# Node stage: second layer norm's statistics moved from bn_stats/bn_aggr to running sums on Vector and Scalar, with new part lags and orders on four engines

A Trainium2 kernel in raw Bass, reviewed for correctness before it was run.

## The reference

~~~python
import numpy as np
import jax
import jax.numpy as jnp
def _softmax(x, axis=-1):
    return jax.nn.softmax(x, axis=axis)
def _gelu(x):
    return jax.nn.gelu(x, approximate=True)
def _silu(x):
    return jax.nn.silu(x)
def _sigmoid(x):
    return jax.nn.sigmoid(x)
def _layernorm(x, axis=-1, eps=1e-05):
    m = jnp.mean(x, axis=axis, keepdims=True)
    v = jnp.var(x, axis=axis, keepdims=True)
    return (x - m) / jnp.sqrt(v + eps)
def _scatter_add(tgt, idx, src, axis=0):
    return tgt.at[idx].add(src)
def _segment_sum(src, seg, n):
    return jax.ops.segment_sum(src, seg, n)
kernel_name = 'mk_gnn_resnorm_d1_gnn_r64_184bc8'
def setup_inputs(seed: int=0):
    np.random.seed(seed)
    _w = jnp.asarray
    def _rec_inputs():
        import jax
        import jax.numpy as jnp
        _gk = jax.random.key(seed)
        x = -0.0003713 + 1 * jax.random.normal(jax.random.fold_in(_gk, 1), (50000, 256), jnp.float32)
        src = jax.random.randint(jax.random.fold_in(_gk, 2), (25000,), 0, 50000, jnp.int32)
        dst = jnp.minimum((50000 * jax.random.uniform(jax.random.fold_in(_gk, 3), (25000,)) ** 2.0).astype(jnp.int32), 49999)
        _o = jnp.argsort(dst, stable=True)
        src = src[_o]
        dst = dst[_o]
        return (x, src, dst)
    x, src, dst = _rec_inputs()
    def _L0_gnn_setup():
        import jax, jax.numpy as jnp
        import numpy as np
        N = 50000
        E = 500000
        D = 256
        key = jax.random.key(seed)
        ks = jax.random.split(key, 12)
        s = 0.02
        x = jax.random.normal(ks[0], (N, D), dtype=jnp.float32)
        edge_index = jax.random.randint(ks[1], (2, E), 0, N, dtype=jnp.int64)
        W1 = jax.random.normal(ks[2], (D, 2 * D), dtype=jnp.float32) * s
        b1 = jax.random.normal(ks[3], (D,), dtype=jnp.float32) * s
        W2 = jax.random.normal(ks[4], (D, D), dtype=jnp.float32) * s
        b2 = jax.random.normal(ks[5], (D,), dtype=jnp.float32) * s
        w_ih = jax.random.normal(ks[6], (3 * D, D), dtype=jnp.float32) * s
        w_hh = jax.random.normal(ks[7], (3 * D, D), dtype=jnp.float32) * s
        b_ih = jax.random.normal(ks[8], (3 * D,), dtype=jnp.float32) * s
        b_hh = jax.random.normal(ks[9], (3 * D,), dtype=jnp.float32) * s
        gamma = jnp.ones((D,), dtype=jnp.float32)
        beta = jnp.zeros((D,), dtype=jnp.float32)
        return {'x': x, 'edge_index': edge_index, 'W1': W1, 'b1': b1, 'W2': W2, 'b2': b2, 'w_ih': w_ih, 'w_hh': w_hh, 'b_ih': b_ih, 'b_hh': b_hh, 'gamma': gamma, 'beta': beta}
    _L0_gnn_all = _L0_gnn_setup()
    _L0_gnn_in = {k: v for k, v in _L0_gnn_all.items() if k in ('W1', 'b1', 'W2', 'b2', 'w_ih', 'w_hh', 'b_ih', 'b_hh', 'gamma', 'beta')}
    del _L0_gnn_all
    return {'x': x, 'src': src, 'dst': dst, 'L0_gnn_W1': _L0_gnn_in['W1'], 'L0_gnn_b1': _L0_gnn_in['b1'], 'L0_gnn_W2': _L0_gnn_in['W2'], 'L0_gnn_b2': _L0_gnn_in['b2'], 'L0_gnn_w_ih': _L0_gnn_in['w_ih'], 'L0_gnn_w_hh': _L0_gnn_in['w_hh'], 'L0_gnn_b_ih': _L0_gnn_in['b_ih'], 'L0_gnn_b_hh': _L0_gnn_in['b_hh'], 'L0_gnn_gamma': _L0_gnn_in['gamma'], 'L0_gnn_beta': _L0_gnn_in['beta']}
def reference(x, src, dst, L0_gnn_W1, L0_gnn_b1, L0_gnn_W2, L0_gnn_b2, L0_gnn_w_ih, L0_gnn_w_hh, L0_gnn_b_ih, L0_gnn_b_hh, L0_gnn_gamma, L0_gnn_beta):
    import jax
    import jax.numpy as jnp
    def _L0_gnn_ref(x, edge_index, W1, b1, W2, b2, w_ih, w_hh, b_ih, b_hh, gamma, beta):
        import jax, jax.numpy as jnp
        import numpy as np
        N = 50000
        E = 500000
        D = 256
        n_nodes = x.shape[0]
        row, col = (edge_index[0], edge_index[1])
        h = jnp.concatenate([x[row], x[col]], axis=-1)
        msgs = jax.nn.silu(h @ W1.T + b1) @ W2.T + b2
        agg = jax.ops.segment_sum(msgs, row, num_segments=n_nodes)
        cnt = jax.ops.segment_sum(jnp.ones((row.shape[0], 1), x.dtype), row, num_segments=n_nodes)
        agg = agg / (cnt + 1e-08)
        gi = agg @ w_ih.T + b_ih
        gh = x @ w_hh.T + b_hh
        i_r, i_z, i_n = jnp.split(gi, 3, axis=-1)
        h_r, h_z, h_n = jnp.split(gh, 3, axis=-1)
        r = jax.nn.sigmoid(i_r + h_r)
        z = jax.nn.sigmoid(i_z + h_z)
        n = jnp.tanh(i_n + r * h_n)
        x_new = (1.0 - z) * n + z * x
        mu = jnp.mean(x_new, axis=-1, keepdims=True)
        var = jnp.var(x_new, axis=-1, keepdims=True)
        return gamma * (x_new - mu) / jnp.sqrt(var + 1e-05) + beta
    edge_index = jnp.stack([src, dst])
    x = _layernorm(x + _L0_gnn_ref(x, edge_index, L0_gnn_W1, L0_gnn_b1, L0_gnn_W2, L0_gnn_b2, L0_gnn_w_ih, L0_gnn_w_hh, L0_gnn_b_ih, L0_gnn_b_hh, L0_gnn_gamma, L0_gnn_beta), axis=-1)
    return x
_drawn_inputs = setup_inputs
def setup_inputs(seed=0):
    import zlib
    import numpy as np
    out = dict(_drawn_inputs(seed))
    spreads = {'L0_gnn_gamma': (1.0, 0.2), 'L0_gnn_beta': (0.0, 0.1)}
    factors = {'L0_gnn_W1': 7.12,
     'L0_gnn_b1': 8.0,
     'L0_gnn_W2': 6.92,
     'L0_gnn_b2': 8.0,
     'L0_gnn_w_ih': 6.696,
     'L0_gnn_b_ih': 5.35,
     'L0_gnn_b_hh': 8.0}
    for name, (base, spread) in spreads.items():
        noise = np.random.default_rng([zlib.crc32(name.encode()), seed]).standard_normal(out[name].shape)
        drawn = base * np.exp(spread * noise) if base else spread * noise
        out[name] = jnp.asarray(drawn.astype(out[name].dtype))
    for name, factor in factors.items():
        out[name] = (out[name] * factor).astype(out[name].dtype)
    return out
~~~

## The kernel before

This version passed the check below.

Parts that the change does not touch are left out, as marked.

~~~python
from contextlib import ExitStack
import numpy as np
import concourse.bass as bass
from concourse import mybir
P = 128
D = 256
KC = D // P
G3 = 3 * D
NODES = 50000
EDGES = 25000
BLOCKS = 392
PAIRS = BLOCKS // 2
NODES_PAD = BLOCKS * P
TILES = 196
EDGES_PAD = TILES * P
QUAD = 4
SPAN = QUAD * P
LAG = 2 * QUAD
QU = 4
TURNS = PAIRS // QU
XE = 4
EU = 4
LOC = G3
HALF = G3 + 4
ROW = 2 * HALF
SLOTS = P - 2
NEVER = -32000.0
MAX_LEVELS = 200
EMPTY = float(1 << 20)
T_LOW = 8
CODE_EXP = 127 + 10 - 24
EPS_LN = 1e-5
EPS_CNT = 1e-8
C_IDENT, C_LOWER, C_UPTO, C_IOTA = 0, P, 2 * P, 3 * P
C_BLOCK = 4 * P
C_CODE = C_BLOCK + BLOCKS
C_PART = C_CODE + TILES
C_SLOT = C_PART + 1
C_ALL = C_SLOT + P
# ... lines 40 to 52 left out
def gnn_layer(nc, x, xt, src, dst, w1t, b1, w2, b2, wiht, whht, bih, bhh, gamma, beta, consts, out):
    f32, f32r, i32 = mybir.dt.float32, mybir.dt.float32r, mybir.dt.int32
    fp16 = mybir.dt.float16
    ACT, ALU = mybir.ActivationFunctionType, mybir.AluOpType
    ctx = ExitStack()
    with ctx:
        def sb(name, shape, dt=f32, until=ctx):
            return until.enter_context(nc.sbuf_tensor(name, shape, dt))
        def sem(name):
            return ctx.enter_context(nc.semaphore(name))
        def sems(name, n):
            return [sem(f"{name}{i}") for i in range(n)]
        messages = nc.dram_tensor("messages", [EDGES_PAD, ROW], f32, kind="Internal").ap()
        sums = [nc.dram_tensor(f"sums{h}", [PAIRS * P, ROW], f32, kind="Internal").ap() for h in range(2)]
        counts = nc.dram_tensor("counts", [2, BLOCKS * P], f32, kind="Internal").ap()
# ... lines 68 to 115 left out
        c_hi, c_lo = sb("c_hi", [P, G3], f32r, until=setup), sb("c_lo", [P, G3], until=setup)
        setup.close()
        msg = sb("msg", [P, EU, ROW], f32r, until=early)
        early.close()
        xs, xts = sb("xs", [P, QU, 2 * D]), sb("xts", [P, QU, 2 * D])
        xb, xn = sb("xb", [P, QU, 2 * D]), sb("xn", [P, QU, 2 * D])
        mg = sb("mg", [P, QU, 2, ROW], f32r)
        oh = sb("oh", [P, QU, 2, P], f32r)
        rz = sb("rz", [P, 2, 2, 2 * D])
        rhn, npre = sb("rhn", [P, 2, 2, D]), sb("npre", [P, 2, 2 * D])
        nt, diff, zd, tg = (sb(n, [P, 2, 2 * D]) for n in ("nt", "diff", "zd", "tg"))
        st1, ag1 = sb("st1", [P, QU, 2, 6]), sb("ag1", [P, QU, 2, 2])
        st2, ag2 = sb("st2", [P, QU, 2, 6]), sb("ag2", [P, QU, 2, 2])
        ve1, ve2, rs1, rs2, nmr = (sb(n, [P, QU, 2]) for n in ("ve1", "ve2", "rs1", "rs2", "nmr"))
        uu, yy = sb("uu", [P, QU, 2 * D]), sb("yy", [P, QU, 2 * D])
        pn = [ctx.enter_context(nc.psum_tensor(f"banks{i}", [P, 2, 2, 512], f32)) for i in range(2)]
        pe_t, p_cum = pn[0][:, 0, 0, :], pn[0][:, 0, 1, :]
        p_tab, p_cnt = pn[0][:, 1, 0, :], pn[0][:, 1, 1, :]
        p_hid, p_g = pn[1][:, 0, :, :], pn[1][:, 1, :, :]
        ld_e, ld_c, ld_w1, ld_w = sem("ld_e"), sem("ld_c"), sem("ld_w1"), sem("ld_w")
        idx_ready, w1_hi, w1_ready = sem("idx_ready"), sem("w1_hi"), sem("w1_ready")
        b2_ready, wc_mm, wc_hi, wc_lo = sem("b2_ready"), sem("wc_mm"), sem("wc_hi"), sem("wc_lo")
        rb_mm, rb_cp, rb_step, rb_ready = sem("rb_mm"), sem("rb_cp"), sem("rb_step"), sem("rb_ready")
        cn_ready, cn_mm, cn_cp, cn_put = sem("cn_ready"), sem("cn_mm"), sem("cn_cp"), sem("cn_put")
        idx_now = sem("idx_now")
# ... lines 141 to 144 left out
        e_oh, e_cum, e_rank, e_one, e_tab = (sem(n) for n in ("e_oh", "e_cum", "e_rank", "e_one", "e_tab"))
        pool_passed, dve_passed, sp_passed = sem("pool_passed"), sem("dve_passed"), sem("sp_passed")
        t_step, tab_ready, rc_step, rc_ready = sem("t_step"), sem("tab_ready"), sem("rc_step"), sem("rc_ready")
        node_const, mg_zero = sem("node_const"), sem("mg_zero")
        lv_top, lv_row, lv_ready = sem("lv_top"), sem("lv_row"), sem("lv_ready")
        v_init, v_cn = sem("v_init"), sem("v_cn")
        v_zero, v_oh, v_tab, v_step, v_rows = (sem(n) for n in ("v_zero", "v_oh", "v_tab", "v_step", "v_rows"))
        v_idx, v_got, v_one, v_sum, v_prev = (sem(n) for n in ("v_idx", "v_got", "v_one", "v_sum", "v_prev"))
        v_acc, v_add, v_put, v_done = (sem(n) for n in ("v_acc", "v_add", "v_put", "v_done"))
        got_c = sems("got_c", QU)
        got_x, got_xt, got_m, n_stored = sems("got_x", QU), sems("got_xt", QU), sems("got_m", 2 * QU), sems("n_stored", QU)
        names = ("n_oh n_sg0 n_sg1 n_sc0 n_sc1 n_g0 n_g1 n_mm n_rz0 n_rz1 n_rhn n_npre n_tanh n_diff n_xb n_zd n_xn"
                 " n_s1 n_a1 n_v1 n_r1 n_tg n_u n_s2 n_a2 n_v2 n_r2 n_nmr n_y").split()
        S = {n: sem(n) for n in names}
        def need(eng, s, value):
            if not isinstance(value, int) or value > 0:
                eng.wait_ge(s, value)
        def need_apart(eng, passed, s, value):
            need(eng, s, value)
            eng.sem_inc(passed)
        def slot(g, u):
            return g * 8 + u
        def ago(g, u, k):
            return g + (u - k) // 8, (u - k) % 8
        def quad(g, u):
# ... lines 170 to 174 left out
        EDGE_SLOTS = TILES + LAG
        EDGE_HEAD = 12
        def edge_slots(eng, part, first=0):
            for n in range(first, EDGE_HEAD):
                part(n // 8, n % 8)
# ... lines 180 to 184 left out
        def nth(q, u):
            return (q if isinstance(q, int) else q - u) // QU + (0 if isinstance(q, int) else u // QU)
        def duo(q, u):
            return q // 2 + 1 if isinstance(q, int) else (q - u) // 2 + u // 2 + 1
        def node_turns(eng, parts, first, last):
            def step(q, u):
                for part, lag in parts:
# ... lines 192 to 203 left out
        W_LOADS = 12
        N_IDX = 16
        RB_STEPS = 9
        CHUNKS = ((0, P), (P, 2 * P), (2 * P, 3 * P), (3 * P, BLOCKS))
        @block.sync
        def _(sp):
# ... lines 210 to 246 left out
            with sp.If(n_levels > 1):
# ... lines 248 to 257 left out
                with sp.Fori(0, n_levels) as lv:
                    with sp.Fori(0, PAIRS) as q:
                        for h in range(2):
                            n = lv * BLOCKS + q * 2 + h
                            sp.dma_start(before[:, :].bitcast(f32), sums[h][bass.ds(q * P, P), :]).then_inc(v_prev, 16)
                            need_apart(sp, sp_passed, v_add, n + 1)
                            sp.dma_start(sums[h][bass.ds(q * P, P), :], put[:, :].bitcast(f32)).then_inc(v_put, 16)
                            need_apart(sp, sp_passed, v_put, n * 16 + 16 * (BLOCKS + 1))
                sp.sem_inc(v_done)
            x_pairs = x.rearrange("(r h) d -> r (h d)", h=2)
            out_pairs = out.rearrange("(r h) d -> r (h d)", h=2)
            def load_counts(q, u):
                need(sp, S["n_sg1"], q - QU + 1)
                sp.dma_start(oh[SLOTS:P, u, :, :].bitcast(f32),
                             counts[:, bass.ds(q * (2 * P), 2 * P)].rearrange("r (h l) -> r h l", h=2)).then_inc(got_c[u], 16)
            def load_x(q, u):
                need(sp, S["n_mm"], q - QU + 1)
                sp.dma_start(xts[:, u, :], xt[bass.ds(q * P, P), :]).then_inc(got_xt[u], 16)
                need(sp, S["n_diff"], q - QU + 1)
                need(sp, S["n_xb"], q - QU + 1)
                sp.dma_start(xs[:, u, :], x_pairs[bass.ds(q * P, P), :]).then_inc(got_x[u], 16)
            def store_y(q, u):
                sp.wait_ge(S["n_y"], q + 1)
                sp.dma_start(out_pairs[bass.ds(q * P, P), :], yy[:, u, :]).then_inc(n_stored[u], 16)
            sp.wait_ge(cn_put, 16 * len(CHUNKS))
            sp.wait_ge(tab_ready, 1)
            node_turns(sp, ((load_counts, 3), (load_x, 3), (store_y, -8)), first=-3, last=8)
            for s in range(QU):
                sp.wait_ge(n_stored[s], 16 * TURNS)
        def gather(dst_tile, table, rows, done, bound=None):
            nc.gpsimd.indirect_dma_start(
                out=dst_tile, out_offset=None, in_=rows,
                in_offset=bass.IndirectOffsetOnAxis(ap=table, axis=0),
                bounds_check=bound, oob_is_err=False).then_inc(done, 16)
        @block.gpsimd
        def _(pool):
            last_row = pool.to_reg(EDGES_PAD - 1)
            pool.wait_ge(ld_e, 32)
            def gather_edges(t0, turn_no, side):
                if not isinstance(turn_no, int) or turn_no >= 2:
                    for u in range(XE):
                        pool.wait_ge(got_dst[u], 16 * (turn_no - 1))
                nc.gpsimd.tensor_copy(src_now[:, side, :], srci[:, bass.ds(t0, XE)]).then_inc(idx_now, 1)
                nc.gpsimd.tensor_copy(dst_now[:, side, :], dsti[:, bass.ds(t0, XE)]).then_inc(idx_now, 1)
                pool.wait_ge(idx_now, 2 * turn_no + 2)
                for u in range(XE):
                    need_apart(pool, pool_passed, e_xt, t0 + (u - XE + 1))
                    gather(xsrc[:, u, :], src_now[:, side, u:u + 1], x, got_src[u])
                    gather(xdst[:, u, :], dst_now[:, side, u:u + 1], x, got_dst[u])
            E_TURNS = TILES // XE
            gather_edges(0, 0, 0)
            nc.gpsimd.memset(halves[:, :], -0.5).then_inc(node_const, 1)
            with pool.Fori(0, E_TURNS // 2) as g:
                for side in range(2):
                    gather_edges((g * 2 + (side + 1)) * XE, g * 2 + (side + 1), (side + 1) % 2)
            for u in range(EU):
                pool.wait_ge(e_stored[u], 16 * (TILES // EU))
            pool.wait_ge(tab_ready, 1)
            pool.wait_ge(mg_zero, 2 * QU)
            def node_stage(summed):
                def copy_rows(q, u):
                    need(pool, S["n_oh"], q - QU + 2)
                    nc.gpsimd.tensor_copy(rows_now[:, 2 * u:2 * u + 4], slot_row[:, bass.ds(2 * q, 4)])\
                        .then_inc(idx_now, 1)
                    pool.wait_ge(idx_now, 2 * E_TURNS + duo(q, u))
                def gather_rows(q, u):
                    if u % 2 == 0 and not summed:
                        copy_rows(q, u)
                    for h in range(2):
                        to = mg[:, u, h, :].bitcast(f32)
                        need_apart(pool, pool_passed, S[f"n_sg{h}"], q - QU + 1)
                        if summed:
                            nc.gpsimd.dma_start(to, sums[h][bass.ds(q * P, P), :])\
                                .then_inc(got_m[2 * u + h], 16)
                        else:
                            gather(to, rows_now[:, 2 * u + h:2 * u + h + 1], messages, got_m[2 * u + h], last_row)
                def add_beta(q, u):
                    need(pool, S["n_u"], q - QU + 1)
                    pool.wait_ge(got_x[u], 16 * (nth(q, u) + 1))
                    nc.gpsimd.tensor_tensor(out=xb[:, u, :], in0=xs[:, u, :], in1=betab[:, :], op=ALU.add)\
                        .then_inc(S["n_xb"], 1)
                def inv_std(q, u, var, ve, free, rs, done):
                    if u % 2 == 1:
                        pool.wait_ge(var, duo(q, u))
                        need(pool, free, q - QU + 1)
                        nc.gpsimd.tensor_tensor(
                            out=rs[:, u - 1:u + 1, :].rearrange("p q h -> p (q h)"),
                            in0=ve[:, u - 1:u + 1, :].rearrange("p q h -> p (q h)"),
                            in1=halves[:, :], op=ALU.pow).then_inc(done, 1)
                def inv_std1(q, u):
                    inv_std(q, u, S["n_v1"], ve1, S["n_u"], rs1, S["n_r1"])
                def inv_std2(q, u):
                    inv_std(q, u, S["n_v2"], ve2, S["n_y"], rs2, S["n_r2"])
                node_turns(pool, ((gather_rows, 4), (inv_std1, -2), (inv_std2, -5), (add_beta, -2)), first=-4, last=5)
            pool.wait_ge(ld_w, 16 * W_LOADS)
            pool.wait_ge(lv_ready, 1)
            n_levels = pool.value_load(levels[0:1, 0:1], min_val=1, max_val=MAX_LEVELS)
            with pool.If(n_levels > 1):
                with pool.Fori(0, n_levels) as lv:
                    with pool.Fori(0, BLOCKS) as b:
                        n = lv * BLOCKS + b
                        pool.wait_ge(v_rows, lv + 1)
                        pool.wait_ge(v_sum, n + 1)
                        nc.gpsimd.tensor_copy(rows_now[:, 0:1], slot_row[:, bass.ds(b, 1)]).then_inc(v_idx, 1)
                        need_apart(pool, pool_passed, v_idx, n + 1)
                        gather(mg[:, 0, 0, :].bitcast(f32), rows_now[:, 0:1], messages, v_got, last_row)
                pool.wait_ge(v_done, 1)
                pool.wait_ge(tab_ready, 2)
                node_stage(True)
            with pool.Else():
                node_stage(False)
        @block.scalar
        def _(act):
            act.wait_ge(ld_w1, 16)
            nc.scalar.activation(w1h[:, :, :], stage[:, :, :], ACT.Copy).then_inc(w1_hi, 1)
            act.wait_ge(ld_w, 16 * W_LOADS)
            def edge_hi(g, u):
                t, k = slot(g, u), quad(g, u)
                act.wait_ge(e_xt, t + 1)
                need(act, e_hid[1], k - 1)
                nc.scalar.activation(eh[:, u // QUAD, :, (u % QUAD) * P:(u % QUAD + 1) * P],
                                     pe_t.rearrange("p (c e) -> p c e", c=2 * KC), ACT.Copy).then_inc(e_hi, 1)
            def edge_silu(g, u):
                m = u % QUAD // 2
                g, u = ago(g, u, QUAD)
                k, side = quad(g, u), u // QUAD
                act.wait_ge(e_hid[m], k + 1)
                need(act, e_sl[m], k)
                nc.scalar.activation(sil[:, m, :], p_hid[:, m, :], ACT.Silu, bias=b1s[:, m:m + 1]).then_inc(e_sil[m], 1)
                need(act, e_g[1], k * QUAD - QUAD)
                nc.scalar.activation(silh[:, side, m, :], p_hid[:, m, :], ACT.Silu, bias=b1s[:, m:m + 1])\
                    .then_inc(e_sh[m], 1)
            def edge_message_hi(g, u, part):
                t = slot(g, u)
                n0, n1 = ((0, 2 * D), (2 * D, G3))[part]
                act.wait_ge(e_g[part], t + 1)
                need(act, e_stored[u % EU], 16 * quad(g, u))
                nc.scalar.activation(msg[:, u % EU, n0:n1], p_g[:, part, 0:n1 - n0], ACT.Copy).then_inc(e_gh[part], 1)
# ... lines 396 to 406 left out
            for i in range(KC):
                act.wait_ge(wc_mm, i + 1)
                for c, (n0, n1) in enumerate(((0, 2 * D), (2 * D, G3))):
                    nc.scalar.activation(wsh[:, i, n0:n1], (p_hid, p_g)[i][:, c, 0:n1 - n0], ACT.Copy).then_inc(wc_hi, 1)
            act.wait_ge(rb_mm, 1)
            nc.scalar.activation(bias_c[:, 0:2 * D], p_hid[:, 0, :], ACT.Copy).then_inc(rb_cp, 1)
            nc.scalar.activation(bias_c[:, 2 * D:G3], p_hid[:, 1, 0:D], ACT.Copy).then_inc(rb_cp, 1)
            nc.scalar.activation(bias_gate[:, 0:2 * D], p_g[:, 0, :], ACT.Copy).then_inc(rb_cp, 1)
            nc.scalar.activation(bias_gate[:, 2 * D:G3], p_g[:, 1, 0:D], ACT.Copy).then_inc(rb_cp, 1)
            nc.scalar.activation(b_hi[:, :], p_g[:, 1, D:2 * D], ACT.Copy).then_inc(rb_cp, 1)
            act.wait_ge(rb_ready, 1)
            edge_slots(act, edge_slot, first=QUAD)
            def gates(q, u, h):
                act.wait_ge(S[f"n_g{h}"], q + 1)
                need(act, S["n_zd"], q - 1)
                nc.scalar.activation(rz[:, u % 2, h, :], pn[u % 2][:, h, 0, :], ACT.Sigmoid).then_inc(S[f"n_rz{h}"], 1)
            def gates0(q, u):
                gates(q, u, 0)
            def gates1(q, u):
                gates(q, u, 1)
            def mean_scale(q, u):
                for h in range(2):
                    act.wait_ge(S[f"n_sg{h}"], q + 1)
                    sums_now = pn[u % 2][:, h, :, :].rearrange("p k n -> p (k n)")[:, 0:G3]
                    nc.scalar.activation(sums_now, sums_now, ACT.Copy, scale=rcount[:, bass.ds(q * 2 + h, 1)])\
                        .then_inc(S[f"n_sc{h}"], 1)
            def tanh(q, u):
                act.wait_ge(S["n_npre"], q + 1)
                need(act, S["n_xn"], q - 1)
                nc.scalar.activation(nt[:, u % 2, :], npre[:, u % 2, :], ACT.Tanh).then_inc(S["n_tanh"], 1)
            def last_norm(q, u):
                act.wait_ge(S["n_nmr"], duo(q, u))
                need(act, n_stored[u], 16 * nth(q, u))
                for h in range(2):
                    last = nc.scalar.activation(yy[:, u, h * D:(h + 1) * D], uu[:, u, h * D:(h + 1) * D],
                                                ACT.Identity, bias=nmr[:, u, h:h + 1], scale=rs2[:, u, h:h + 1])
                last.then_inc(S["n_y"], 1)
            for r in range(2):
                act.wait_ge(cn_mm, r + 1)
                nc.scalar.activation(count_rows[:, :, r, :], p_hid[:, r, :].rearrange("p (c l) -> p c l", l=P), ACT.Copy)\
                    .then_inc(cn_cp, 1)
            act.wait_ge(rc_ready, 1)
            node_turns(act, ((tanh, -1), (last_norm, -7), (gates0, 0), (mean_scale, 1), (gates1, 0)), first=-1, last=8)
        @block.vector
        def _(dve):
            dve.wait_ge(ld_e, 32)
            dve.wait_ge(ld_c, 16)
            nc.vector.tensor_copy(lower[:, :], cst[:, C_LOWER:C_LOWER + P]).then_inc(idx_ready, 1)
            nc.vector.tensor_copy(upto[:, :], cst[:, C_UPTO:C_UPTO + P]).then_inc(idx_ready, 1)
            nc.vector.tensor_copy(iota[:, :], cst[:, C_IOTA:C_IOTA + P]).then_inc(idx_ready, 1)
            nc.vector.tensor_copy(slots[:, :], cst[:, C_SLOT:C_SLOT + P]).then_inc(idx_ready, 1)
            nc.vector.tensor_copy(blocks[:, :], cst[:, C_BLOCK:C_BLOCK + BLOCKS]).then_inc(idx_ready, 1)
            nc.vector.tensor_scalar(iota1[:, :], cst[:, C_IOTA:C_IOTA + P], 1.0, None, ALU.add).then_inc(idx_ready, 1)
            nc.vector.tensor_scalar(pairi[:, :], srci[:, :], 8, None, ALU.arith_shift_right).then_inc(idx_ready, 1)
            nc.vector.tensor_scalar(parity[:, :], srci[:, :], 1, None, ALU.bitwise_and).then_inc(idx_ready, 1)
            nc.vector.tensor_scalar(place[:, :], srci[:, :], 1, None, ALU.arith_shift_right).then_inc(idx_ready, 1)
            nc.vector.memset(ones[:, :].bitcast(f32), 1.0).then_inc(idx_ready, 1)
            nc.vector.memset(ranks[:, :], 0.0).then_inc(idx_ready, 1)
            dve.wait_ge(idx_ready, 11)
            nc.vector.tensor_copy(pairf[:, :], pairi[:, :]).then_inc(idx_ready, 1)
            nc.vector.tensor_copy(parityf[:, :], parity[:, :]).then_inc(idx_ready, 1)
            nc.vector.tensor_scalar(loci[:, :], place[:, :], 127, None, ALU.bitwise_and).then_inc(idx_ready, 1)
            dve.wait_ge(idx_ready, 14)
            nc.vector.scalar_tensor_tensor(out=blkf[:, :], in0=pairf[:, :], scalar=2.0, in1=parityf[:, :],
                                           op0=ALU.mult, op1=ALU.add).then_inc(idx_ready, 1)
            nc.vector.tensor_scalar(locf[:, :], loci[:, :], 1.0, None, ALU.add).then_inc(idx_ready, 1)
            dve.wait_ge(idx_ready, N_IDX)
            dve.wait_ge(w1_hi, 1)
# ... lines 475 to 498 left out
            def edge_one_hots(g, u):
                t = slot(g, u)
                need(dve, e_tab, t - 1)
                nc.vector.tensor_scalar(ohl[:, u % 2, :], iota[:, :], 1.0, locf[:, bass.ds(t, 1)],
                                        ALU.add, ALU.is_equal).then_inc(e_one, 1)
                dve.wait_ge(e_rank, t + 1)
                r = rank[:, u % 2:u % 2 + 1]
                nc.vector.tensor_scalar(oha[:, u % 2, :], slots[:, :], r, cst[:, bass.ds(C_CODE + t, 1)],
                                        ALU.is_equal, ALU.mult).then_inc(e_one, 1)
                nc.vector.tensor_copy(ranks[:, bass.ds(t, 1)], r).then_inc(e_one, 1)
            def edge_silu_lo(g, u):
# ... lines 510 to 551 left out
            nc.vector.tensor_tensor(b_lo[:, :], p_g[:, 1, D:2 * D], b_hi[:, :].bitcast(f32), ALU.subtract).then_inc(rb_step, 1)
            nc.vector.tensor_scalar(c_lo[:, :], bias_c[:, :], ident[:, SLOTS:SLOTS + 1], None, ALU.mult).then_inc(rb_step, 1)
            dve.wait_ge(rb_step, 3)
            nc.vector.tensor_scalar(b_lo[:, :], b_lo[:, :], ident[:, 1:2], None, ALU.mult).then_inc(rb_step, 1)
            nc.vector.scalar_tensor_tensor(out=c_lo[:, :], in0=bias_gate[:, :], scalar=ident[:, P - 1:P], in1=c_lo[:, :],
                                           op0=ALU.mult, op1=ALU.add).then_inc(rb_step, 1)
            dve.wait_ge(rb_step, 5)
            nc.vector.scalar_tensor_tensor(out=bias_hn[:, :], in0=b_hi[:, :].bitcast(f32), scalar=ident[:, 0:1],
                                           in1=b_lo[:, :], op0=ALU.mult, op1=ALU.add).then_inc(rb_step, 1)
            nc.vector.tensor_copy(c_hi[:, :], c_lo[:, :]).then_inc(rb_step, 1)
            dve.wait_ge(rb_step, 7)
# ... lines 563 to 570 left out
            edge_slots(dve, edge_slot, first=QUAD)
            def make_table(step, n, done):
                code = p_tab[:, 0:BLOCKS].bitcast(i32)
                high, low, place_ = (slot_bits[:, k, :] for k in range(3))
                empty, first, row, summed = (slot_parts[:, k, :] for k in range(4))
                nc.vector.tensor_scalar(slot_used[:, :], p_tab[:, 0:BLOCKS], 0.0, None, ALU.is_gt).then_inc(step, 1)
                nc.vector.tensor_scalar(empty, p_tab[:, 0:BLOCKS], 0.0, EMPTY, ALU.is_equal, ALU.mult).then_inc(step, 1)
                nc.vector.tensor_scalar(high, code, 23, None, ALU.arith_shift_right).then_inc(step, 1)
                nc.vector.tensor_scalar(low, code, 13, T_LOW - 1, ALU.arith_shift_right, ALU.bitwise_and)\
                    .then_inc(step, 1)
# ... lines 581 to 585 left out
                nc.vector.scalar_tensor_tensor(out=row, in0=low, scalar=float(P), in1=place_,
                                               op0=ALU.mult, op1=ALU.add).then_inc(step, 1)
                dve.wait_ge(step, n + 7)
                nc.vector.tensor_tensor(summed, first, row, ALU.add).then_inc(step, 1)
                dve.wait_ge(step, n + 8)
                nc.vector.tensor_tensor(slot_row[:, :], summed, empty, ALU.add).then_inc(done, 1)
            TABLE_STEPS = 8
            dve.wait_ge(e_one, 3 * TILES)
# ... lines 594 to 596 left out
            nc.vector.tensor_copy(edges_of[:, :], p_cnt[:, 0:BLOCKS]).then_inc(cn_ready, 1)
            nc.vector.tensor_scalar(at_least_1[:, :], p_cnt[:, 0:BLOCKS], 1.0, None, ALU.max).then_inc(cn_ready, 1)
            dve.wait_ge(cn_ready, 2)
            nc.vector.tensor_scalar(rcount[:, :], at_least_1[:, :], EPS_CNT, None, ALU.add).then_inc(rc_step, 1)
            dve.wait_ge(lv_row, 1)
            nc.vector.reduce_max(levf[:, :], p_cum[0:1, 0:P], axis=mybir.AxisListType.X).then_inc(lv_top, 1)
            dve.wait_ge(lv_top, 2)
            nc.vector.tensor_scalar(levi[:, :], levf[:, :], 521.0, 65536.0, ALU.mult, ALU.add).then_inc(lv_top, 1)
            dve.wait_ge(lv_top, 3)
            nc.vector.tensor_scalar(levels[:, :], levi[:, :], 16, None, ALU.arith_shift_right).then_inc(lv_ready, 1)
            dve.wait_ge(rc_step, 1)
            nc.vector.reciprocal(rcount[:, :], rcount[:, :]).then_inc(rc_ready, 1)
# ... lines 609 to 616 left out
            with dve.If(n_levels > 1):
# ... lines 618 to 626 left out
                def first_sums(b, stored):
# ... lines 628 to 631 left out
                    nc.vector.scalar_tensor_tensor(out=total[:, 1, :], in0=bias_gate[:, :],
                                                   scalar=at_least_1[:, bass.ds(b, 1)], in1=total[:, 0, :],
                                                   op0=ALU.mult, op1=ALU.add).then_inc(v_acc, 1)
                    dve.wait_ge(v_acc, b * 3 + 2)
                    nc.vector.tensor_copy(put[:, 0:G3], total[:, 1, :]).then_inc(v_acc, 1)
# ... lines 637 to 642 left out
                with dve.Fori(0, n_levels) as lv:
# ... lines 644 to 651 left out
                    make_table(v_step, lv * (TABLE_STEPS + 1), v_rows)
                    nc.vector.tensor_scalar(ranks[:, :], ranks[:, :], float(-SLOTS), None, ALU.add).then_inc(v_step, 1)
                    need_apart(dve, dve_passed, v_step, (lv + 1) * (TABLE_STEPS + 1))
                    with dve.Fori(0, BLOCKS) as b:
# ... lines 656 to 666 left out
                        nc.vector.tensor_tensor(total[:, 1, :], total[:, 0, :], before[:, HALF:HALF + G3].bitcast(f32),
                                                ALU.add).then_inc(v_acc, 1)
                        dve.wait_ge(v_acc, n * 3 + (3 * BLOCKS + 2))
                        nc.vector.tensor_copy(put[:, 0:G3], total[:, 1, :]).then_inc(v_acc, 1)
# ... lines 671 to 674 left out
                dve.wait_ge(tab_ready, 2)
            def one_hot(q, u):
                for h in range(2):
                    need(dve, S[f"n_sg{h}"], q - QU + 1)
# ... lines 679 to 682 left out
                last.then_inc(S["n_oh"], 1)
            def gated_h(q, u):
                dve.wait_ge(S["n_rz0"], q + 1)
                dve.wait_ge(S["n_rz1"], q + 1)
                dve.wait_ge(S["n_mm"], q + 1)
                nc.vector.tensor_tensor(rhn[:, u % 2, :, :], rz[:, u % 2, :, 0:D], pn[u % 2][:, :, 1, D:2 * D], ALU.mult)\
                    .then_inc(S["n_rhn"], 1)
            def n_input(q, u):
                dve.wait_ge(S["n_rhn"], q + 1)
                need(dve, S["n_tanh"], q - 1)
                nc.vector.tensor_tensor(npre[:, u % 2, :].rearrange("p (h d) -> p h d", h=2), rhn[:, u % 2, :, :],
                                        pn[u % 2][:, :, 1, 0:D], ALU.add).then_inc(S["n_npre"], 1)
            def subtract_n(q, u):
                dve.wait_ge(S["n_tanh"], q + 1)
                dve.wait_ge(got_x[u], 16 * (nth(q, u) + 1))
                nc.vector.tensor_tensor(diff[:, u % 2, :], xs[:, u, :], nt[:, u % 2, :], ALU.subtract)\
                    .then_inc(S["n_diff"], 1)
            def z_diff(q, u):
                dve.wait_ge(S["n_diff"], q + 1)
                nc.vector.tensor_tensor(zd[:, u % 2, :].rearrange("p (h d) -> p h d", h=2), rz[:, u % 2, :, D:2 * D],
                                        diff[:, u % 2, :].rearrange("p (h d) -> p h d", h=2), ALU.mult)\
                    .then_inc(S["n_zd"], 1)
            def x_new(q, u):
                dve.wait_ge(S["n_zd"], q + 1)
                nc.vector.tensor_tensor(xn[:, u, :], zd[:, u % 2, :], nt[:, u % 2, :], ALU.add).then_inc(S["n_xn"], 1)
            def stats(q, u, tile, passed, st, done):
                dve.wait_ge(passed, q + 1)
                for h in range(2):
                    last = nc.vector.bn_stats(st[:, u, h, :], tile[:, u, h * D:(h + 1) * D])
                last.then_inc(done, 1)
            def aggregate(q, u, passed, st, ag, done):
                need_apart(dve, dve_passed, passed, q + 1)
                for h in range(2):
                    last = nc.vector.bn_aggr(ag[:, u, h, :], st[:, u, h, :])
                last.then_inc(done, 1)
            def var_eps(q, u, passed, ag, ve, done):
                if u % 2 == 1:
                    dve.wait_ge(passed, q + 1)
                    nc.vector.tensor_scalar(ve[:, u - 1:u + 1, :], ag[:, u - 1:u + 1, :, 1], EPS_LN, None, ALU.add)\
                        .then_inc(done, 1)
            def scale_gamma(q, u):
                dve.wait_ge(S["n_a1"], q + 1)
                for h in range(2):
                    last = nc.vector.scalar_tensor_tensor(
                        out=tg[:, u % 2, h * D:(h + 1) * D], in0=xn[:, u, h * D:(h + 1) * D],
                        scalar=ag1[:, u, h, 0:1], in1=gammab[:, :], op0=ALU.subtract, op1=ALU.mult)
                last.then_inc(S["n_tg"], 1)
            def residual(q, u):
                dve.wait_ge(S["n_tg"], q + 1)
                dve.wait_ge(S["n_r1"], duo(q, u))
                dve.wait_ge(S["n_xb"], q + 1)
                need(dve, S["n_y"], q - QU + 1)
                for h in range(2):
                    last = nc.vector.scalar_tensor_tensor(
                        out=uu[:, u, h * D:(h + 1) * D], in0=tg[:, u % 2, h * D:(h + 1) * D],
                        scalar=rs1[:, u, h:h + 1], in1=xb[:, u, h * D:(h + 1) * D], op0=ALU.mult, op1=ALU.add)
                last.then_inc(S["n_u"], 1)
            def minus_mean(q, u):
                if u % 2 == 1:
                    dve.wait_ge(S["n_r2"], duo(q, u))
                    need(dve, S["n_y"], q - QU + 1)
                    nc.vector.scalar_tensor_tensor(out=nmr[:, u - 1:u + 1, :], in0=ag2[:, u - 1:u + 1, :, 0], scalar=-1.0,
                                                   in1=rs2[:, u - 1:u + 1, :], op0=ALU.mult, op1=ALU.mult)\
                        .then_inc(S["n_nmr"], 1)
            def stats1(q, u):
                stats(q, u, xn, S["n_xn"], st1, S["n_s1"])
            def stats2(q, u):
                stats(q, u, uu, S["n_u"], st2, S["n_s2"])
            def aggregate1(q, u):
                aggregate(q, u, S["n_s1"], st1, ag1, S["n_a1"])
            def aggregate2(q, u):
                aggregate(q, u, S["n_s2"], st2, ag2, S["n_a2"])
            def var_eps1(q, u):
                var_eps(q, u, S["n_a1"], ag1, ve1, S["n_v1"])
            def var_eps2(q, u):
                var_eps(q, u, S["n_a2"], ag2, ve2, S["n_v2"])
            node_turns(dve, ((gated_h, -1), (n_input, -1), (residual, -4), (one_hot, 3), (stats2, -4), (subtract_n, -1),
                             (z_diff, -1), (aggregate2, -4), (x_new, -1), (var_eps2, -4), (stats1, -1), (scale_gamma, -3),
                             (aggregate1, -1), (minus_mean, -5), (var_eps1, -1)), first=-3, last=6)
        @block.tensor
        def _(pe):
            def mm(out_, lhsT, rhs, start, stop, skip=False):
                return nc.tensor.matmul(out_, lhsT, rhs, start=start, stop=stop, skip_group_check=skip)
            pe.wait_ge(ld_c, 16)
            pe.wait_ge(idx_ready, N_IDX)
            def edge_transpose(g, u):
                t, nth_ = slot(g, u), quad(g, u) + 1
                pe.wait_ge(got_src[u % XE], 16 * nth_)
                pe.wait_ge(got_dst[u % XE], 16 * nth_)
                need(pe, e_lo, t)
                for c in range(2 * KC):
                    tile = (xsrc if c < KC else xdst)[:, u % XE, (c % KC) * P:(c % KC + 1) * P]
                    last = nc.tensor.transpose(pe_t[:, c * P:(c + 1) * P], tile, ident)
                last.then_inc(e_xt, 1)
            def edge_earlier(g, u, first=False):
                pe.wait_ge(e_oh, slot(g, u) + 1)
                mm(p_cum[:, 0:BLOCKS], lower[:, :], ohb[:, u % 2, :], first, True, True).then_inc(e_cum, 1)
            def edge_table(g, u, first=False):
                t = slot(g, u)
                pe.wait_ge(e_rank, t + 1)
                mm(p_cum[:, 0:BLOCKS], upto[:, :], ohb[:, u % 2, :], False, True, True)
                pe.wait_ge(e_one, 3 * t + 2)
                mm(p_cnt[:, 0:BLOCKS], ohl[:, u % 2, :], ohb[:, u % 2, :], first, True, True)
                mm(p_tab[:, 0:BLOCKS], oha[:, u % 2, :], ohb[:, u % 2, :], first, True, True).then_inc(e_tab, 1)
            def edge_hidden(g, u):
                m, c0 = u % QUAD // 2, u % 2 * KC
# ... lines 789 to 867 left out
            with pe.If(n_levels > 1):
                pe.sem_inc(v_tab)
                pe.sem_inc(v_sum)
                with pe.Fori(0, n_levels) as lv:
                    def level_tile(t, first):
                        pe.wait_ge(v_oh, (lv * TILES + t) * 2 + 2)
                        mm(p_tab[:, 0:BLOCKS], oha[:, 0, :], ohb[:, 0, :], first, True, True).then_inc(v_tab, 1)
                    level_tile(0, True)
                    with pe.Fori(1, TILES) as t:
# ... lines 877 to 904 left out
def kernel(x, src, dst, L0_gnn_W1, L0_gnn_b1, L0_gnn_W2, L0_gnn_b2, L0_gnn_w_ih, L0_gnn_w_hh,
# ... lines 906 to 925 left out
    for name, a in ins.items():
        arrays[f"in_{name}"] = a
        args.append(nc.dram_tensor(f"in_{name}", a.shape, mybir.dt.from_np(a.dtype), kind="ExternalInput").ap())
    args.append(nc.dram_tensor("out_y", (NODES_PAD, D), mybir.dt.float32, kind="ExternalOutput").ap())
# ... lines 930 to 933 left out
~~~

## The change

The final layer norm no longer needs a bn_stats/bn_aggr pass over `uu`. `residual` emits each row's sum through `accum_out`, Vector turns it into a negated mean, and Scalar sums the squared deviations with a `Square` activation. Vector and GpSimd then form the variance, inverse deviation and shift once per pair instead of once per two pairs. The row load is split from `load_x`, and the lags and part orders on sync, GpSimd, Scalar and Vector are retuned to shorten the pipeline and lighten the Vector engine.

~~~diff
--- before.py
+++ after.py
@@ -124,9 +124,10 @@
         rz = sb("rz", [P, 2, 2, 2 * D])
         rhn, npre = sb("rhn", [P, 2, 2, D]), sb("npre", [P, 2, 2 * D])
         nt, diff, zd, tg = (sb(n, [P, 2, 2 * D]) for n in ("nt", "diff", "zd", "tg"))
         st1, ag1 = sb("st1", [P, QU, 2, 6]), sb("ag1", [P, QU, 2, 2])
-        st2, ag2 = sb("st2", [P, QU, 2, 6]), sb("ag2", [P, QU, 2, 2])
+        usum, nm2, sq2 = (sb(n, [P, QU, 2]) for n in ("usum", "nm2", "sq2"))
+        square = sb("square", [P, D])
         ve1, ve2, rs1, rs2, nmr = (sb(n, [P, QU, 2]) for n in ("ve1", "ve2", "rs1", "rs2", "nmr"))
         uu, yy = sb("uu", [P, QU, 2 * D]), sb("yy", [P, QU, 2 * D])
         pn = [ctx.enter_context(nc.psum_tensor(f"banks{i}", [P, 2, 2, 512], f32)) for i in range(2)]
         pe_t, p_cum = pn[0][:, 0, 0, :], pn[0][:, 0, 1, :]
@@ -153,9 +154,9 @@
         v_acc, v_add, v_put, v_done = (sem(n) for n in ("v_acc", "v_add", "v_put", "v_done"))
         got_c = sems("got_c", QU)
         got_x, got_xt, got_m, n_stored = sems("got_x", QU), sems("got_xt", QU), sems("got_m", 2 * QU), sems("n_stored", QU)
         names = ("n_oh n_sg0 n_sg1 n_sc0 n_sc1 n_g0 n_g1 n_mm n_rz0 n_rz1 n_rhn n_npre n_tanh n_diff n_xb n_zd n_xn"
-                 " n_s1 n_a1 n_v1 n_r1 n_tg n_u n_s2 n_a2 n_v2 n_r2 n_nmr n_y").split()
+                 " n_s1 n_a1 n_v1 n_r1 n_tg n_u n_nm2 n_sq2 n_v2 n_r2 n_nmr n_y").split()
         S = {n: sem(n) for n in names}
         def need(eng, s, value):
             if not isinstance(value, int) or value > 0:
                 eng.wait_ge(s, value)
@@ -272,17 +273,18 @@
                              counts[:, bass.ds(q * (2 * P), 2 * P)].rearrange("r (h l) -> r h l", h=2)).then_inc(got_c[u], 16)
             def load_x(q, u):
                 need(sp, S["n_mm"], q - QU + 1)
                 sp.dma_start(xts[:, u, :], xt[bass.ds(q * P, P), :]).then_inc(got_xt[u], 16)
+            def load_rows(q, u):
                 need(sp, S["n_diff"], q - QU + 1)
                 need(sp, S["n_xb"], q - QU + 1)
                 sp.dma_start(xs[:, u, :], x_pairs[bass.ds(q * P, P), :]).then_inc(got_x[u], 16)
             def store_y(q, u):
                 sp.wait_ge(S["n_y"], q + 1)
                 sp.dma_start(out_pairs[bass.ds(q * P, P), :], yy[:, u, :]).then_inc(n_stored[u], 16)
             sp.wait_ge(cn_put, 16 * len(CHUNKS))
             sp.wait_ge(tab_ready, 1)
-            node_turns(sp, ((load_counts, 3), (load_x, 3), (store_y, -8)), first=-3, last=8)
+            node_turns(sp, ((load_counts, 3), (load_x, 3), (load_rows, 2), (store_y, -7)), first=-3, last=7)
             for s in range(QU):
                 sp.wait_ge(n_stored[s], 16 * TURNS)
         def gather(dst_tile, table, rows, done, bound=None):
             nc.gpsimd.indirect_dma_start(
@@ -331,25 +333,27 @@
                                 .then_inc(got_m[2 * u + h], 16)
                         else:
                             gather(to, rows_now[:, 2 * u + h:2 * u + h + 1], messages, got_m[2 * u + h], last_row)
                 def add_beta(q, u):
+                    pool.wait_ge(S["n_rz1"], min(q + 2, PAIRS) if isinstance(q, int) else q + 2)
                     need(pool, S["n_u"], q - QU + 1)
                     pool.wait_ge(got_x[u], 16 * (nth(q, u) + 1))
                     nc.gpsimd.tensor_tensor(out=xb[:, u, :], in0=xs[:, u, :], in1=betab[:, :], op=ALU.add)\
                         .then_inc(S["n_xb"], 1)
-                def inv_std(q, u, var, ve, free, rs, done):
+                def inv_std1(q, u):
                     if u % 2 == 1:
-                        pool.wait_ge(var, duo(q, u))
-                        need(pool, free, q - QU + 1)
+                        pool.wait_ge(S["n_v1"], duo(q, u))
+                        need(pool, S["n_u"], q - QU + 1)
                         nc.gpsimd.tensor_tensor(
-                            out=rs[:, u - 1:u + 1, :].rearrange("p q h -> p (q h)"),
-                            in0=ve[:, u - 1:u + 1, :].rearrange("p q h -> p (q h)"),
-                            in1=halves[:, :], op=ALU.pow).then_inc(done, 1)
-                def inv_std1(q, u):
-                    inv_std(q, u, S["n_v1"], ve1, S["n_u"], rs1, S["n_r1"])
+                            out=rs1[:, u - 1:u + 1, :].rearrange("p q h -> p (q h)"),
+                            in0=ve1[:, u - 1:u + 1, :].rearrange("p q h -> p (q h)"),
+                            in1=halves[:, :], op=ALU.pow).then_inc(S["n_r1"], 1)
                 def inv_std2(q, u):
-                    inv_std(q, u, S["n_v2"], ve2, S["n_y"], rs2, S["n_r2"])
-                node_turns(pool, ((gather_rows, 4), (inv_std1, -2), (inv_std2, -5), (add_beta, -2)), first=-4, last=5)
+                    pool.wait_ge(S["n_v2"], q + 1)
+                    need(pool, S["n_y"], q - QU + 1)
+                    nc.gpsimd.tensor_tensor(out=rs2[:, u, :], in0=ve2[:, u, :], in1=halves[:, 0:2], op=ALU.pow)\
+                        .then_inc(S["n_r2"], 1)
+                node_turns(pool, ((add_beta, -2), (gather_rows, 4), (inv_std1, -2), (inv_std2, -5)), first=-4, last=5)
             pool.wait_ge(ld_w, 16 * W_LOADS)
             pool.wait_ge(lv_ready, 1)
             n_levels = pool.value_load(levels[0:1, 0:1], min_val=1, max_val=MAX_LEVELS)
             with pool.If(n_levels > 1):
@@ -434,20 +438,27 @@
                 act.wait_ge(S["n_npre"], q + 1)
                 need(act, S["n_xn"], q - 1)
                 nc.scalar.activation(nt[:, u % 2, :], npre[:, u % 2, :], ACT.Tanh).then_inc(S["n_tanh"], 1)
             def last_norm(q, u):
-                act.wait_ge(S["n_nmr"], duo(q, u))
+                act.wait_ge(S["n_nmr"], q + 1)
                 need(act, n_stored[u], 16 * nth(q, u))
                 for h in range(2):
                     last = nc.scalar.activation(yy[:, u, h * D:(h + 1) * D], uu[:, u, h * D:(h + 1) * D],
                                                 ACT.Identity, bias=nmr[:, u, h:h + 1], scale=rs2[:, u, h:h + 1])
                 last.then_inc(S["n_y"], 1)
+            def squares(q, u):
+                act.wait_ge(S["n_nm2"], q + 1)
+                need(act, S["n_v2"], q - QU + 1)
+                for h in range(2):
+                    last = nc.scalar.activation(square[:, :], uu[:, u, h * D:(h + 1) * D], ACT.Square,
+                                                bias=nm2[:, u, h:h + 1], accum_out=sq2[:, u, h:h + 1])
+                last.then_inc(S["n_sq2"], 1)
             for r in range(2):
                 act.wait_ge(cn_mm, r + 1)
                 nc.scalar.activation(count_rows[:, :, r, :], p_hid[:, r, :].rearrange("p (c l) -> p c l", l=P), ACT.Copy)\
                     .then_inc(cn_cp, 1)
             act.wait_ge(rc_ready, 1)
-            node_turns(act, ((tanh, -1), (last_norm, -7), (gates0, 0), (mean_scale, 1), (gates1, 0)), first=-1, last=8)
+            node_turns(act, ((last_norm, -6), (tanh, -1), (gates0, 0), (mean_scale, 1), (squares, -4), (gates1, 0)), first=-1, last=7)
         @block.vector
         def _(dve):
             dve.wait_ge(ld_e, 32)
             dve.wait_ge(ld_c, 16)
@@ -704,23 +715,8 @@
                     .then_inc(S["n_zd"], 1)
             def x_new(q, u):
                 dve.wait_ge(S["n_zd"], q + 1)
                 nc.vector.tensor_tensor(xn[:, u, :], zd[:, u % 2, :], nt[:, u % 2, :], ALU.add).then_inc(S["n_xn"], 1)
-            def stats(q, u, tile, passed, st, done):
-                dve.wait_ge(passed, q + 1)
-                for h in range(2):
-                    last = nc.vector.bn_stats(st[:, u, h, :], tile[:, u, h * D:(h + 1) * D])
-                last.then_inc(done, 1)
-            def aggregate(q, u, passed, st, ag, done):
-                need_apart(dve, dve_passed, passed, q + 1)
-                for h in range(2):
-                    last = nc.vector.bn_aggr(ag[:, u, h, :], st[:, u, h, :])
-                last.then_inc(done, 1)
-            def var_eps(q, u, passed, ag, ve, done):
-                if u % 2 == 1:
-                    dve.wait_ge(passed, q + 1)
-                    nc.vector.tensor_scalar(ve[:, u - 1:u + 1, :], ag[:, u - 1:u + 1, :, 1], EPS_LN, None, ALU.add)\
-                        .then_inc(done, 1)
             def scale_gamma(q, u):
                 dve.wait_ge(S["n_a1"], q + 1)
                 for h in range(2):
                     last = nc.vector.scalar_tensor_tensor(
@@ -734,32 +730,42 @@
                 need(dve, S["n_y"], q - QU + 1)
                 for h in range(2):
                     last = nc.vector.scalar_tensor_tensor(
                         out=uu[:, u, h * D:(h + 1) * D], in0=tg[:, u % 2, h * D:(h + 1) * D],
-                        scalar=rs1[:, u, h:h + 1], in1=xb[:, u, h * D:(h + 1) * D], op0=ALU.mult, op1=ALU.add)
+                        scalar=rs1[:, u, h:h + 1], in1=xb[:, u, h * D:(h + 1) * D], op0=ALU.mult, op1=ALU.add,
+                        accum_out=usum[:, u, h:h + 1])
                 last.then_inc(S["n_u"], 1)
             def minus_mean(q, u):
+                dve.wait_ge(S["n_u"], q + 1)
+                need(dve, S["n_nmr"], q - QU + 1)
+                nc.vector.tensor_scalar(nm2[:, u, :], usum[:, u, :], -1.0 / D, None, ALU.mult).then_inc(S["n_nm2"], 1)
+            def var_eps2(q, u):
+                dve.wait_ge(S["n_sq2"], q + 1)
+                need(dve, S["n_r2"], q - QU + 1)
+                nc.vector.tensor_scalar(ve2[:, u, :], sq2[:, u, :], 1.0 / D, EPS_LN, ALU.mult, ALU.add)\
+                    .then_inc(S["n_v2"], 1)
+            def shift(q, u):
+                dve.wait_ge(S["n_r2"], q + 1)
+                need(dve, S["n_y"], q - QU + 1)
+                nc.vector.tensor_tensor(nmr[:, u, :], nm2[:, u, :], rs2[:, u, :], ALU.mult).then_inc(S["n_nmr"], 1)
+            def stats1(q, u):
+                dve.wait_ge(S["n_xn"], q + 1)
+                for h in range(2):
+                    last = nc.vector.bn_stats(st1[:, u, h, :], xn[:, u, h * D:(h + 1) * D])
+                last.then_inc(S["n_s1"], 1)
+            def aggregate1(q, u):
+                need_apart(dve, dve_passed, S["n_s1"], q + 1)
+                for h in range(2):
+                    last = nc.vector.bn_aggr(ag1[:, u, h, :], st1[:, u, h, :])
+                last.then_inc(S["n_a1"], 1)
+            def var_eps1(q, u):
                 if u % 2 == 1:
-                    dve.wait_ge(S["n_r2"], duo(q, u))
-                    need(dve, S["n_y"], q - QU + 1)
-                    nc.vector.scalar_tensor_tensor(out=nmr[:, u - 1:u + 1, :], in0=ag2[:, u - 1:u + 1, :, 0], scalar=-1.0,
-                                                   in1=rs2[:, u - 1:u + 1, :], op0=ALU.mult, op1=ALU.mult)\
-                        .then_inc(S["n_nmr"], 1)
-            def stats1(q, u):
-                stats(q, u, xn, S["n_xn"], st1, S["n_s1"])
-            def stats2(q, u):
-                stats(q, u, uu, S["n_u"], st2, S["n_s2"])
-            def aggregate1(q, u):
-                aggregate(q, u, S["n_s1"], st1, ag1, S["n_a1"])
-            def aggregate2(q, u):
-                aggregate(q, u, S["n_s2"], st2, ag2, S["n_a2"])
-            def var_eps1(q, u):
-                var_eps(q, u, S["n_a1"], ag1, ve1, S["n_v1"])
-            def var_eps2(q, u):
-                var_eps(q, u, S["n_a2"], ag2, ve2, S["n_v2"])
-            node_turns(dve, ((gated_h, -1), (n_input, -1), (residual, -4), (one_hot, 3), (stats2, -4), (subtract_n, -1),
-                             (z_diff, -1), (aggregate2, -4), (x_new, -1), (var_eps2, -4), (stats1, -1), (scale_gamma, -3),
-                             (aggregate1, -1), (minus_mean, -5), (var_eps1, -1)), first=-3, last=6)
+                    dve.wait_ge(S["n_a1"], q + 1)
+                    nc.vector.tensor_scalar(ve1[:, u - 1:u + 1, :], ag1[:, u - 1:u + 1, :, 1], EPS_LN, None, ALU.add)\
+                        .then_inc(S["n_v1"], 1)
+            node_turns(dve, ((gated_h, -1), (n_input, -1), (var_eps2, -5), (residual, -4), (one_hot, 3), (minus_mean, -4),
+                             (subtract_n, -1), (z_diff, -1), (x_new, -1), (scale_gamma, -3), (stats1, -1), (shift, -5),
+                             (aggregate1, -1), (var_eps1, -1)), first=-3, last=5)
         @block.tensor
         def _(pe):
             def mm(out_, lhsT, rhs, start, stop, skip=False):
                 return nc.tensor.matmul(out_, lhsT, rhs, start=start, stop=stop, skip_group_check=skip)
~~~

## The check

The check is the build for the chip, then a run in the instruction-level simulator with its race detector on. The run must end, and the outputs must be finite and agree with the reference within bounds. The ways it can end:

A. it passes
B. a data race: two accesses to the same memory (SBUF, PSUM or DRAM) that nothing orders, a PSUM bank conflict among them
C. a semaphore race: a wait that different increments can meet, or an increment or clear that is not ordered with a wait and can change what the wait sees
D. deadlock or hang: instructions wait on each other for ever, whether the build finds the cycle, the simulator stops, or the run times out
E. NaN or inf turns up in an output or on the way
F. wrong values: finite, but they differ from the reference by more than the check allows
G. a read of memory that was never written or still holds another tile's data, or an access out of bounds
H. the build refuses the kernel: no space, an operand or instruction that the hardware rules do not allow, or a check of the builder such as low-precision accumulation
I. the chip stops the program with an error

## The review, before the run

Notation: a part with lag L at step s handles pair s+L. Slots are `u` = pair mod 4.

**New buffers**
- `usum`: `residual` writes it, and `minus_mean` reads it after `wait_ge(S["n_u"], q + 1)`. The increment sits on the second half only, the same in-order pattern that `scale_gamma` and `n_tg` already use. `residual(q+4)` runs at step q+8. By then `var_eps2(q)`, at step q+5, has waited on `n_sq2`, which follows `n_nm2`. Safe.
- `nm2`: read by `squares` and `shift`. Its rewrite needs `n_nmr` ≥ q-3, so `shift(q-4)` is done. That shift followed `n_r2`, `n_v2` and `n_sq2`, so `squares(q-4)` is done too.
- `sq2`: `squares` needs `n_v2` ≥ q-3, and the reader waits on `n_sq2`. Safe.
- `ve2`: the rewrite needs `n_r2` ≥ q-3, and GpSimd waits `n_v2` ≥ q+1. Safe.
- `rs2`, `nmr`, `uu`: rewrites need `n_y` ≥ q-3. `last_norm` runs after `shift` and `squares` of the same pair, so that one wait covers every reader.
- `xs`: `load_rows` keeps both `n_diff` and `n_xb`.
- `square`: never read, written twice per call. Successive calls are ordered: `minus_mean(q+1)` comes after `var_eps2(q)` in Vector's step q+5, and `var_eps2(q)` waited on `n_sq2`. Between h=0 and h=1 only Scalar's program order stands. The Scalar engine is a strict FIFO and this is write after write, not read after write.

**Counts**
`n_v2`, `n_r2` and `n_nmr` used to step once per two pairs and now step once per pair. Every remaining waiter uses q+1 or q-QU+1; no `duo` survives on them. `n_r1` and `n_v1` keep `duo`. Each of these semaphores still has one incrementing engine. Two names leave and two enter, so the semaphore total is unchanged.

**Deadlock, step s**
- GpSimd opens with `add_beta(s-2)`, which now waits for `gates1(s-1)`, the end of Scalar step s-1.
- That Scalar step needs `shift(s-7)` (Vector step s-2), `n_input(s-2)` and `minus_mean(s-5)` (Vector step s-1).
- Vector step s-1, up to `minus_mean`, needs GpSimd step s-2 at the latest (`n_r1` for an even pair). Sync step s-2 needs `add_beta(s-4)`, also GpSimd step s-2.
- `shift(s-5)` in Vector step s needs `inv_std2(s-5)` at the end of GpSimd step s. That needs `var_eps2(s-5)`, earlier in the same Vector step, and hence `squares(s-5)` from Scalar step s-1.
- `last_norm(s-6)` needs Vector step s-1. `store_y(s-7)` needs Scalar step s-1.
- `squares(s-4)` before `gates1(s)` needs Vector step s only as far as `minus_mean`, which needs Scalar step s-1.

Every edge goes to an earlier step or an earlier place in the same step, so no cycle appears.

**Ends**
Pair 195 reaches `store_y` at step 202 (last=7), `shift` and `inv_std2` at step 200 (last=5), and `last_norm` at step 201 (last=7). `min(q + 2, PAIRS)` caps the last `n_rz1` wait at 196. In the dynamic loop the +4 lag keeps q+2 below 196.

**Numerics**
`Square(uu + nm2)` is a two-pass variance in fp32, so there is no cancellation. `sq2/D + EPS_LN`, raised to -0.5, matches the reference. The Scalar pages give `func(scale*in+bias)` with an accumulator summed over the free dimension, which is what `squares` relies on. In `residual` the accumulated value is the row sum.

**Space and aliasing**
The net growth is about 860 bytes per partition, mostly `square`. The total is not visible. The new tiles may overlie edge-phase memory, but their first writes come at step 4, after every engine has left the edge phase.

**Least trust**
The `square` scratch within one call, if the detector refuses same-engine write after write. Next is `accum_out` on `scalar_tensor_tensor`, if the builder restricts it.

A 76%, B 9%, C 2%, D 4%, E 1%, F 3%, G 1%, H 4%, I 0%.

Forecast: A

## The result

The version failed with a data race.

~~~text
RaceCondition: Single-core race (core 0)
WRITE(square) without proper synchronization with prior op WRITE(square) which is Activation instruction #822, but this WRITE is only synchronized with Activation instructions through #817.
Prior Instruction I-2050 : ACT Activation wait:S[n_nm2]>=1 out=[dt.float32@square_set:[[256, 128], [1, 256]], dt.float32@sq2_set:[[8, 128], [1, 1]]] in=[dt.float32@uu_set:[[2048, 128], [1, 256]], dt.float32@nm2_set:[[8, 128], [1, 1]], 1, 0] func=ActivationFunctionType.Square 
Current Instruction I-2051 : ACT Activation out=[dt.float32@square_set:[[256, 128], [1, 256]], dt.float32@sq2_set+1:[[8, 128], [1, 1]]] in=[dt.float32@uu_set+256:[[2048, 128], [1, 256]], dt.float32@nm2_set+1:[[8, 128], [1, 1]], 1, 0] func=ActivationFunctionType.Square  update:S[n_sq2]++1
~~~

## The repair

A later version passed the same check. Against the failing version:

~~~diff
--- before.py
+++ after.py
@@ -120,19 +120,18 @@
         xs, xts = sb("xs", [P, QU, 2 * D]), sb("xts", [P, QU, 2 * D])
         xb, xn = sb("xb", [P, QU, 2 * D]), sb("xn", [P, QU, 2 * D])
         mg = sb("mg", [P, QU, 2, ROW], f32r)
         oh = sb("oh", [P, QU, 2, P], f32r)
         rz = sb("rz", [P, 2, 2, 2 * D])
         rhn, npre = sb("rhn", [P, 2, 2, D]), sb("npre", [P, 2, 2 * D])
         nt, diff, zd, tg = (sb(n, [P, 2, 2 * D]) for n in ("nt", "diff", "zd", "tg"))
         st1, ag1 = sb("st1", [P, QU, 2, 6]), sb("ag1", [P, QU, 2, 2])
         usum, nm2, sq2 = (sb(n, [P, QU, 2]) for n in ("usum", "nm2", "sq2"))
-        square = sb("square", [P, D])
         ve1, ve2, rs1, rs2, nmr = (sb(n, [P, QU, 2]) for n in ("ve1", "ve2", "rs1", "rs2", "nmr"))
         uu, yy = sb("uu", [P, QU, 2 * D]), sb("yy", [P, QU, 2 * D])
         pn = [ctx.enter_context(nc.psum_tensor(f"banks{i}", [P, 2, 2, 512], f32)) for i in range(2)]
         pe_t, p_cum = pn[0][:, 0, 0, :], pn[0][:, 0, 1, :]
         p_tab, p_cnt = pn[0][:, 1, 0, :], pn[0][:, 1, 1, :]
         p_hid, p_g = pn[1][:, 0, :, :], pn[1][:, 1, :, :]
         ld_e, ld_c, ld_w1, ld_w = sem("ld_e"), sem("ld_c"), sem("ld_w1"), sem("ld_w")
         idx_ready, w1_hi, w1_ready = sem("idx_ready"), sem("w1_hi"), sem("w1_ready")
         b2_ready, wc_mm, wc_hi, wc_lo = sem("b2_ready"), sem("wc_mm"), sem("wc_hi"), sem("wc_lo")
@@ -442,20 +441,21 @@
                 act.wait_ge(S["n_nmr"], q + 1)
                 need(act, n_stored[u], 16 * nth(q, u))
                 for h in range(2):
                     last = nc.scalar.activation(yy[:, u, h * D:(h + 1) * D], uu[:, u, h * D:(h + 1) * D],
                                                 ACT.Identity, bias=nmr[:, u, h:h + 1], scale=rs2[:, u, h:h + 1])
                 last.then_inc(S["n_y"], 1)
             def squares(q, u):
                 act.wait_ge(S["n_nm2"], q + 1)
                 need(act, S["n_v2"], q - QU + 1)
+                need(act, n_stored[u], 16 * nth(q, u))
                 for h in range(2):
-                    last = nc.scalar.activation(square[:, :], uu[:, u, h * D:(h + 1) * D], ACT.Square,
+                    last = nc.scalar.activation(yy[:, u, h * D:(h + 1) * D], uu[:, u, h * D:(h + 1) * D], ACT.Square,
                                                 bias=nm2[:, u, h:h + 1], accum_out=sq2[:, u, h:h + 1])
                 last.then_inc(S["n_sq2"], 1)
             for r in range(2):
                 act.wait_ge(cn_mm, r + 1)
                 nc.scalar.activation(count_rows[:, :, r, :], p_hid[:, r, :].rearrange("p (c l) -> p c l", l=P), ACT.Copy)\
                     .then_inc(cn_cp, 1)
             act.wait_ge(rc_ready, 1)
             node_turns(act, ((last_norm, -6), (tanh, -1), (gates0, 0), (mean_scale, 1), (squares, -4), (gates1, 0)), first=-1, last=7)
         @block.vector
~~~

## Which parts matter

Each of these was run through the same check:

- only the part of the repair at lines 451 to 452 (from `for h in range(2):`) of the failing version: passed the check

## Why

The fault lies in `squares`, which makes two activations per call and sends the elementwise result of both to the same tile:

`last = nc.scalar.activation(square[:, :], uu[:, u, h * D:(h + 1) * D], ACT.Square,`

The inputs differ by `h`, and the accumulator outputs `sq2[:, u, h:h + 1]` are different columns. The destination `square[:, :]` does not depend on `h`. The h=0 and h=1 instructions therefore write all 256 columns of all 128 partitions of the same memory, one straight after the other.

No semaphore stands between them. The waits of `squares` come before the loop, and its one increment, `last.then_inc(S["n_sq2"], 1)`, belongs to the second activation. The first raises no semaphore, so no increment stands between the two writes for Scalar to wait on.

The message shows this on the first pair. I-2050 is h=0. It carries `wait:S[n_nm2]>=1`, which is `q + 1` for q = 0, and it reads `uu` and `nm2` at offset 0. I-2051 is h=1. It reads `uu_set+256` and `nm2_set+1`, carries the `n_sq2` update and has no wait. Both have `square_set:[[256, 128], [1, 256]]` as output.

The prior write is Activation instruction #822. The second write is ordered only with Activation completions through #817, so #822 is not covered. Here the detector did not accept the issue order of the Scalar engine as ordering between two overlapping writes.

The line that removes the fault is the new destination, `yy[:, u, h * D:(h + 1) * D]`. The two halves are disjoint, so the pair of writes no longer overlaps. The part at lines 451 to 452, run with `square` still allocated, passed the check. That part begins at the unchanged loop line before which the new wait is inserted, so it appears to hold the wait as well. The wait stands before the loop and cannot order the two writes inside it. It is a cure of the overlap rather than a way to hide it.

The later overwrite of the same bytes by `last_norm` is ordered. The chain runs from `n_sq2` to `var_eps2`, then `n_v2`, `inv_std2`, `n_r2`, `shift` and `n_nmr`, on which `last_norm` waits with `q + 1`.

Deleting `square = sb("square", [P, D])` has no part in the cure. It frees 1024 bytes per partition.

No run shown separates the added `need(act, n_stored[u], 16 * nth(q, u))` from the new destination. The wait addresses a different hazard, which the new destination brings in: the store of pair q-4 reads `yy[:, u, :]`, and `squares(q, u)` now writes that slot before `last_norm(q, u)` has waited for the store. `residual` waits only for `n_y`, which says that `yy` was written, not that its store has ended. No printed line other than the new wait covers this.

No run shown tells whether the check would pass without that wait. On the printed code nothing else orders the store before the new write, so the wait belongs to the repair.

## On a chip

On the code shown, the fault itself should do no harm on a chip: nothing reads `square`, so it does not matter which write lands last, and the sums go to separate columns of `sq2`. No skill page reports a measurement of two unsynchronised ScalarE writes to one SBUF tile, so that judgement rests on the code alone.

## The review in hindsight

The review found the exact place and named it as deserving least trust, yet forecast A with 9% on B. The step that went wrong is "Between h=0 and h=1 only Scalar's program order stands. The Scalar engine is a strict FIFO and this is write after write, not read after write."

It assumed that FIFO issue order is enough for the detector. The queue order says when instructions start, and the check asks which completions a write is known to follow.

The review had used the stricter standard one sentence earlier. For successive calls it traced a semaphore chain through `var_eps2` and `n_sq2`, and within the call it dropped that requirement.

The printed code also gave a hint against the assumption. Vector repeatedly waits on semaphores it raised itself, as in `dve.wait_ge(rc_step, 1)` before the in-place `reciprocal`, and `need_apart(dve, dve_passed, S["n_s1"], q + 1)`. Both of these also read what the earlier instruction wrote, so they do not prove the rule for write after write. Other two-half loops, such as `last_norm`, `residual` and `scale_gamma`, index their output by `h`, and `square[:, :]` does not.

The cross-engine analysis of semaphore counts and step order was not contradicted by the later runs.

## What to carry to other kernels

When a change adds a throwaway output, such as the elementwise result of an instruction wanted only for its accumulator, treat it as a real buffer: back-to-back writes to it on one engine, TensorE apart, need a wait or an explicit drain between them, or disjoint destinations. In this check, program order on one engine did not order two overlapping writes, even though nothing reads the bytes. When the scratch is redirected into an existing buffer, list that buffer's earlier readers, in-flight stores included, and wait for them before the new write.
